# A change to a kernel

A Trainium2 kernel in raw Bass. Each change is traced through the code before it is run; then its result is given, and at the end why.

## The inputs

From the reference program:

~~~python
kernel_name = 'mk_adj_preln_d2_adj_128_95fbd6'
_drawn_inputs = setup_inputs
def setup_inputs(seed: int = 0):
    np.random.seed(seed)
    _w = jnp.asarray
    def _rec_inputs():
        import jax
        import jax.numpy as jnp
        _gk = jax.random.key(seed)
        x = -0.000929 + 1 * jax.random.normal(jax.random.fold_in(_gk, 1), (8192, 128), jnp.float32)
        _a = jax.random.bernoulli(jax.random.fold_in(_gk, 2), 0.00195312, (8192, 8192))
        _a = jnp.logical_or(_a, jnp.swapaxes(_a, -1, -2))
        _a = jnp.logical_or(_a, jnp.eye(8192, dtype=bool))
        adj = _a.astype(jnp.int32)
        return x, adj
    x, adj = _rec_inputs()
    def _L0_gnn_setup():
        import jax
        import jax.numpy as jnp
        import numpy as np
        from jax import lax
        N = 8192
        F = 128
        CHUNK = 64
        key = jax.random.key(seed)
        kx, ka = jax.random.split(key)
        X = jax.random.normal(kx, (N, F), dtype=jnp.float32)
        adj = jax.random.randint(ka, (N, N), 0, 2, dtype=jnp.int32)
        return {'X': X, 'adj': adj}
    _L0_gnn_all = _L0_gnn_setup()
    _L0_gnn_in = {k: v for k, v in _L0_gnn_all.items() if k in ()}
    del _L0_gnn_all
    def _L1_gnn_setup():
        import jax, jax.numpy as jnp
        import numpy as np
        NEG_INF = -9000000000000000.0
        ALPHA = 0.2
        key = jax.random.key(seed)
        k1, k2, k3, k4 = jax.random.split(key, 4)
        N, F_IN, H, D = (8192, 128, 4, 32)
        h = jax.random.normal(k1, (N, F_IN), dtype=jnp.float32)
        adj = jax.random.randint(k2, (N, N), 0, 2, dtype=jnp.int32)
        W = jax.random.normal(k3, (F_IN, H * D), dtype=jnp.float32) * (1.0 / np.sqrt(F_IN))
        a = jax.random.normal(k4, (1, H, 2 * D), dtype=jnp.float32)
        return {'h': h, 'adj': adj, 'W': W, 'a': a}
    _L1_gnn_all = _L1_gnn_setup()
    _L1_gnn_in = {k: v for k, v in _L1_gnn_all.items() if k in ('W', 'a', )}
    del _L1_gnn_all
    return {
        "x": x,
        "adj": adj,
        "L1_gnn_W": _L1_gnn_in["W"],
        "L1_gnn_a": _L1_gnn_in["a"],
    }
def setup_inputs(seed=0):
    import zlib
    import numpy as np
    out = dict(_drawn_inputs(seed))
    spreads = {}
    factors = {}
    for name, (base, spread) in spreads.items():
        noise = np.random.default_rng([zlib.crc32(name.encode()), seed]).standard_normal(out[name].shape)
        drawn = base * np.exp(spread * noise) if base else spread * noise
        out[name] = jnp.asarray(drawn.astype(out[name].dtype))
    for name, factor in factors.items():
        out[name] = (out[name] * factor).astype(out[name].dtype)
    return out
~~~

## The kernel

This version passes the check below. Parts that the changes do not touch are left out, as marked.

~~~python
from contextlib import ExitStack
import concourse.bass as bass
import concourse.mybir as mybir
NODES = 8192
FEAT = 128
HEADS = 4
HDIM = FEAT // HEADS
ROWS = 128
TILES = NODES // ROWS
CHUNK = 128
CHUNKS = NODES // CHUNK
SLOTS = 64
ROUNDS = SLOTS // 8
GROW = FEAT + HEADS
WINDOW = 8
PLACES = WINDOW * ROWS
LEAD = WINDOW + 2
BLOCK_ORDER = [1, 4, 2, 5, 7, 0, 6, 3]
COUNT, NODE, NODE1 = SLOTS, SLOTS + 1, SLOTS + 2
RECORD = SLOTS + 3
LEVELS = [*range(26, 46), 48, 52, 56, 60, 64]
DIGIT = 128
BLOCK = SLOTS
BLOCKS = NODES // BLOCK
EPS = 1e-5
SLOPE = 0.2
MASKED = 9.0e15
PAD_SCORE = -1.0e17
ALL = 16
def gnn_program(nc, x, adj, weight, attn, out):
    f32, bf16, i32, u32 = mybir.dt.float32, mybir.dt.bfloat16, mybir.dt.int32, mybir.dt.uint32
    ALU, ACT, AX = mybir.AluOpType, mybir.ActivationFunctionType, mybir.AxisListType
    node_table = nc.dram_tensor("node_table", (NODES + 1, FEAT), f32).ap()
    attn_table = nc.dram_tensor("attn_table", (NODES + 1, GROW), f32).ap()
    mid = nc.dram_tensor("mid", (NODES, FEAT), f32).ap()
    ctx = ExitStack()
    with ctx:
        def sb(name, shape, dt=f32):
            return ctx.enter_context(nc.sbuf_tensor(name, shape, dt))
        def ps(name, shape):
            return ctx.enter_context(nc.psum_tensor(name, shape, f32))
        def sem(name):
            return ctx.enter_context(nc.semaphore(name))
        adj_in = [sb(f"adj_in{b}", [ROWS, NODES], i32) for b in range(2)]
        keys = sb("keys", [ROWS, NODES], bf16)
        gath = [sb(f"gath{b}", [ROWS, SLOTS, GROW]) for b in range(2)]
        records = sb("records", [ROWS, TILES, RECORD], u32)
        stage = [sb(f"stage{s}", [ROWS, RECORD], u32) for s in range(4)]
        built = sb("built", [ROWS, WINDOW, RECORD])
        node_number = sb("node_number", [ROWS, TILES, 2])
        tie = sb("tie", [ROWS, WINDOW])
        sort_key = sb("sort_key", [ROWS, WINDOW])
        int_space = [sb(f"int_space{d}", [ROWS, max(CHUNKS * 8, WINDOW * RECORD)], u32) for d in range(2)]
        built_int, digit_int = (v[:, 0:WINDOW * RECORD].rearrange("p (k r) -> p k r", r=RECORD) for v in int_space)
        cand, cand_base = (v[:, 0:CHUNKS * 8].bitcast(f32).rearrange("p (c k) -> p c k", k=8) for v in int_space)
        digits = [sb(f"digits{d}", [ROWS, WINDOW, RECORD], bf16) for d in range(2)]
        standing = sb("standing", [ROWS, WINDOW])
        place_number = sb("place_number", [ROWS, PLACES], mybir.dt.int16)
        onehot = sb("onehot", [ROWS, WINDOW, PLACES], bf16)
        key_diag = onehot[:, 0:2, :].rearrange("p k n -> p (k n)").bitcast(f32).rearrange("p (k r) -> p k r", r=ROWS)
        column_number = sb("column_number", [ROWS, CHUNK], bf16)
        chunk_base = sb("chunk_base", [ROWS, CHUNKS])
        is_nb = sb("is_nb", [ROWS, SLOTS])
        square_sum = sb("square_sum", [ROWS, TILES])
        listed = sb("listed", [ROWS, TILES])
# ... lines 66 to 81 left out
        ones = sb("ones", [ROWS, ROWS])
        ident = sb("ident", [ROWS, ROWS])
        w_cat = sb("w_cat", [FEAT, FEAT + 2 * HEADS])
        w_T = sb("w_T", [FEAT, FEAT])
        a_blocks = sb("a_blocks", [FEAT, 2 * HEADS])
        pad_row = sb("pad_row", [1, GROW])
        score = sb("score", [ROWS, HEADS, SLOTS])
        prob = sb("prob", [ROWS, HEADS, SLOTS])
        peak = sb("peak", [ROWS, HEADS])
        total = sb("total", [ROWS, HEADS])
        agg = sb("agg", [ROWS, FEAT])
        neg = sb("neg", [ROWS, FEAT])
        neg_exp = sb("neg_exp", [ROWS, FEAT])
        pos = sb("pos", [ROWS, FEAT])
# ... lines 96 to 99 left out
        bad_count = sb("bad_count", [1, 1], i32)
        peak_new = sb("peak_new", [ROWS, HEADS])
        rescale = sb("rescale", [ROWS, HEADS])
        part = pos
        part_sum = sb("part_sum", [ROWS, HEADS])
        p_keys = ps("p_keys", [ROWS, PLACES])
        p_sorted = ps("p_sorted", [ROWS, WINDOW, ROWS])
# ... lines 107 to 117 left out
        pad_made = sem("pad_made")
        setup = sem("setup")
        var_made = sem("var_made")
        std_made = sem("std_made")
# ... lines 122 to 133 left out
        keys_used = sem("keys_used")
        build_step = sem("build_step")
        diag_made = sem("diag_made")
        keys_spread = sem("keys_spread")
# ... lines 138 to 148 left out
        pool_holds = sem("pool_holds")
        post_step = sem("post_step")
        tile_var = sem("tile_var")
        tile_std = sem("tile_std")
# ... lines 153 to 160 left out
        mid_stored = [sem(f"mid_stored{b}") for b in range(2)]
        check_step = sem("check_step")
        bad_row_made = sem("bad_row_made")
        bad_summed = sem("bad_summed")
# ... lines 165 to 169 left out
        out_ready = sem("out_ready")
        attn_step = sem("attn_step")
        score_made = sem("score_made")
        prob_made = sem("prob_made")
        neg_made = sem("neg_made")
        neg_exped = sem("neg_exped")
# ... lines 176 to 183 left out
        dense_free = sem("dense_free")
        dense_step = sem("dense_step")
        dense_score = sem("dense_score")
        dense_exp = sem("dense_exp")
# ... lines 188 to 192 left out
        attn_rows = attn_table[1:NODES + 1, :].rearrange("(t p) f -> t p f", p=ROWS)
        node_blocks = node_table[1:NODES + 1, :].rearrange("(c k) f -> c k f", k=BLOCK)
        attn_blocks = attn_table[1:NODES + 1, :].rearrange("(c k) f -> c k f", k=BLOCK)
        all_x = gath[0][:, 0:TILES, 0:FEAT]
        all_sq = gath[1][:, 0:TILES, 0:FEAT]
        class Tile:
            def __init__(self, v, j):
                self.v, self.j = v, j
                self.number = WINDOW * v + j
                self.half = (WINDOW // 2) * v + j // 2
                self.b, self.s, self.k = j % 2, j % 4, j % WINDOW
                self.window = v + j // WINDOW
            def plus(self, d):
                return Tile(self.v, self.j + d)
        def tile_of(rows, t):
            return rows[bass.ds(t, 1), :, :].rearrange("o p f -> (o p) f")
        def column(tensor, t):
            return tensor[:, bass.ds(t, 1), :].rearrange("p o c -> p (o c)")
        def stepper(engine, semaphore):
            count = [0]
            engine.sem_clear(semaphore)
            def step(ins):
                count[0] += 1
                ins.then_inc(semaphore, 1)
                engine.wait_ge(semaphore, count[0])
            return step
        def steps(engine, body):
            for j in range(LEAD):
                body(Tile(0, j), None)
            turns = (TILES - 2 * WINDOW) // WINDOW
            with engine.Fori(0, turns) as v:
                for j in range(WINDOW):
                    body(Tile(v, j + LEAD), Tile(v, j))
            for j in range(turns * WINDOW, TILES):
                body(Tile(0, j + LEAD) if j + LEAD < TILES else None, Tile(0, j))
        def sorted_tiles(engine, body, per_turn=WINDOW):
            with engine.Fori(0, TILES // WINDOW - 1) as v:
                for j in range(WINDOW):
                    body(Tile(v, j))
            for j in range(TILES - WINDOW, TILES):
                body(Tile(0, j))
        def level_of(slot):
            return max([level for level in LEVELS if level <= slot], default=0)
        def by_level(engine, length, levels, body):
            if len(levels) == 1:
                body(levels[0])
                return
            mid_level = len(levels) // 2
            with engine.If(length <= levels[mid_level - 1]):
                by_level(engine, length, levels[:mid_level], body)
            with engine.Else():
                by_level(engine, length, levels[mid_level:], body)
        def longest(engine, s):
            return engine.value_load(stage[s][0:1, COUNT:COUNT + 1], min_val=0, max_val=SLOTS)
        @block.sync
        def _(sp):
            sp.sem_inc(squares_done, 2)
            def load_adj(n):
                sp.wait_ge(squares_done, n.number + 1)
                sp.dma_start(adj_in[n.b][:], tile_of(adj_rows, n.number)).then_inc(adj_loaded[n.b], ALL)
# ... lines 253 to 257 left out
            for h in range(HEADS):
                for col, lo in ((h, HDIM), (HEADS + h, 0)):
                    sp.dma_start(a_blocks[h * HDIM:(h + 1) * HDIM, col:col + 1],
                                 attn[0, h, lo:lo + HDIM].unsqueeze(1)).then_inc(a_loaded, ALL)
            def turn(n, q):
                if n is not None and not (isinstance(n.v, int) and n.number + 2 >= TILES):
                    load_adj(n.plus(2))
                if q is None and n.number == 5:
                    sp.wait_ge(nodes_relued, TILES // 4)
                    sp.dma_start(node_table[1:NODES + 1, :].rearrange("(t p) f -> p t f", p=ROWS), all_x).then_inc(nodes_stored, ALL)
                if q is not None:
                    sp.wait_ge(mid_made, q.number + 1)
                    sp.dma_start(tile_of(mid_rows, q.number), mid_t[q.b][:]).then_inc(mid_stored[q.b], ALL)
# ... lines 271 to 277 left out
                def load_mid(q):
                    sp.wait_ge(out_made, q.number + 1)
                    sp.dma_start(mid_t[q.b][:], tile_of(mid_rows, q.number)).then_inc(mid_loaded[q.b], ALL)
                sorted_tiles(sp, load_mid)
            with sp.Else():
                def dense_blocks(t_all, rows_of, width):
                    with sp.Fori(0, BLOCKS // 2) as c2:
                        for b in range(2):
                            n = t_all * BLOCKS + 2 * c2 + b
                            sp.wait_ge(dense_free, n + 1)
                            src = rows_of[bass.ds(2 * c2 + b, 1), :, :].rearrange("o k f -> (o k) f")
                            sp.dma_start(gath[b][:, :, 0:width], src.unsqueeze(0).to_broadcast([ROWS, BLOCK, width])).then_inc(dense_loaded[b], ALL)
                for b in range(2):
                    sp.wait_ge(scattered[b], ALL * (1 + TILES // 2))
# ... lines 292 to 311 left out
        def _(pool):
            pool.memset(a_blocks[:], 0.0).then_inc(a_zeroed, 1)
            def numbers(tensor, pattern, base, step):
                pool.iota(tensor, pattern=pattern, base=base, channel_multiplier=step,
                          allow_small_or_imprecise_dtypes=True).then_inc(const_made, 1)
            numbers(column_number[:], [[1, CHUNK]], 1, 0)
            numbers(chunk_base[:], [[CHUNK, CHUNKS]], 0, 0)
            numbers(node_number[:], [[ROWS, TILES], [1, 2]], 0, 1)
            numbers(place_number[:], [[2, PLACES]], 1 - PLACES, 0)
# ... lines 321 to 336 left out
            def gather_row(dst, table, s, col, done):
                pool.indirect_dma_start(dst, None, table, bass.IndirectOffsetOnAxis(ap=stage[s][:, col:col + 1], axis=0)).then_inc(done, ALL)
# ... lines 339 to 359 left out
            def gather_max(q):
                pool.wait_ge(buffers_free, q.number + 1)
                pool.sem_inc(pool_holds, 1)
                pool.wait_ge(list_ready, q.number + 1)
                pool.sem_inc(pool_holds, 1)
                gather_row(x_t[q.b][:], x, q.s, NODE, gathered[q.b])
                gather(node_table, FEAT, q, gathered[q.b])
            def scatter_row(q):
                pool.wait_ge(row_made, q.number + 1)
                pool.sem_inc(pool_holds, 1)
                pool.indirect_dma_start(attn_table, bass.IndirectOffsetOnAxis(ap=stage[q.s][:, NODE1:NODE1 + 1], axis=0),
                                        row_t[q.b][:], None).then_inc(scattered[q.b], ALL)
            def turn(q):
                if not (isinstance(q.v, int) and q.number == TILES - 1):
                    gather_max(q.plus(1))
                scatter_row(q)
# ... lines 376 to 382 left out
                def gather_attn(q):
                    pool.wait_ge(attn_buffers_free, q.number + 1)
                    pool.sem_inc(pool_holds, 1)
                    pool.wait_ge(stage_ready, q.number + 1)
                    pool.sem_inc(pool_holds, 1)
                    gather(attn_table, GROW, q, attn_gathered[q.b])
                def scatter_out(q):
                    pool.wait_ge(out_ready, q.number + 1)
                    pool.sem_inc(pool_holds, 1)
                    pool.indirect_dma_start(out, bass.IndirectOffsetOnAxis(ap=stage[q.s][:, NODE:NODE + 1], axis=0),
                                            out_t[q.b][:], None).then_inc(scattered[q.b], ALL)
                def attn_turn(q):
                    if not (isinstance(q.v, int) and q.number == TILES - 1):
                        gather_attn(q.plus(1))
                    scatter_out(q)
# ... lines 398 to 412 left out
            def spread_keys(w):
                pe.wait_ge(diag_made, w + 1)
                diag = key_diag.rearrange("p k r -> p (k r)")
                for c in range(0, PLACES, 512):
                    last = nc.tensor.matmul(p_keys[:, c:c + 512], ones[:], diag[:, c:c + 512], start=True, stop=True)
                last.then_inc(keys_spread, 1)
            def sort_window(w):
                pe.wait_ge(records_made, w + 1)
                pe.wait_ge(digits_made, w + 1)
                pe.wait_ge(onehots_made, w + 1)
                terms = [(k, d) for k in range(WINDOW) for d in range(2)]
                for q, place in enumerate(BLOCK_ORDER):
                    for k, d in terms:
                        last = nc.tensor.matmul(p_sorted[:, q, 0:RECORD], onehot[:, k, place * ROWS:(place + 1) * ROWS],
                                                digits[d][:, k, :], start=(k, d) == terms[0], stop=(k, d) == terms[-1])
                last.then_inc(sorted_done, 1)
            def project(s):
                pe.wait_ge(tile_normed, s + 1)
                nc.tensor.transpose(p_T[:], normed[:], ident[:]).then_inc(transposed, 1)
                pe.wait_ge(T_copied, s + 1)
                nc.tensor.matmul(p_row[:], normed_T[:], w_cat[:], start=True, stop=True).then_inc(projected, 1)
            def turn(n, q):
                window_built = n is not None and n.k == WINDOW - 1
                if window_built:
                    spread_keys(n.window)
                if q is not None:
                    project(q.number)
                if window_built:
                    sort_window(n.window)
# ... lines 442 to 452 left out
        def _(act):
# ... lines 454 to 456 left out
            def over_tiles(body, done):
                with act.Fori(0, TILES // 4) as v:
                    for j in range(4):
                        last = body(4 * v + j)
                    last.then_inc(done, 1)
            def input_sums():
                act.wait_ge(all_x_loaded, ALL)
                over_tiles(lambda t: nc.scalar.activation(column(all_sq, t), column(all_x, t), ACT.Copy,
                                                          accum_out=sums[:, bass.ds(t, 1)]), sums_made)
            def input_variances():
                act.wait_ge(neg_mean_made, 1)
                over_tiles(lambda t: nc.scalar.activation(column(all_sq, t), column(all_x, t), ACT.Square, bias=neg_mean[:, bass.ds(t, 1)],
                                                          accum_out=var_sums[:, bass.ds(t, 1)]), var_made)
                act.wait_ge(var_made, TILES // 4)
                nc.scalar.activation(stat_r[:], var_sums[:], ACT.Sqrt, bias=eps_t[:], scale=1.0 / FEAT).then_inc(std_made, 1)
            def input_normed():
                act.wait_ge(shifts_made, 1)
                over_tiles(lambda t: nc.scalar.activation(column(all_x, t), column(all_x, t), ACT.Relu, bias=shifts[:, bass.ds(t, 1)],
                                                          scale=stat_r[:, bass.ds(t, 1)]), nodes_relued)
            def cast(n):
                act.wait_ge(adj_loaded[n.b], ALL * (n.half + 1))
                act.wait_ge(keys_used, n.number + 1)
                nc.scalar.activation(keys[:], adj_in[n.b][:], ACT.Copy).then_inc(cast_done, 1)
            def square(n):
                act.wait_ge(cast_done, n.number + 1)
                nc.scalar.activation(adj_in[n.b][:].bitcast(f32), adj_in[n.b][:], ACT.Square, bias=quarter[:],
                                     accum_out=square_sum[:, bass.ds(n.number, 1)]).then_inc(squares_done, 1)
            def sort_places(w):
                act.wait_ge(keys_spread, w + 1)
                for k in range(WINDOW):
                    last = nc.scalar.activation(onehot[:, k, :], p_keys[:], ACT.Sign, scale=-1.0, bias=sort_key[:, k:k + 1],
                                                accum_out=standing[:, k:k + 1])
                last.then_inc(standing_made, 1)
                act.wait_ge(standing_made, w + 1)
# ... lines 491 to 495 left out
            def take_records(w):
                act.wait_ge(sorted_done, w + 2)
                nc.scalar.activation(records[:, bass.ds(w * WINDOW, WINDOW), :], p_sorted[:, :, 0:RECORD],
                                     ACT.Copy).then_inc(records_made, 1)
            def norm_and_row(t, s, b, stored, value):
                act.wait_ge(tile_var, s + 1)
                nc.scalar.activation(std[:], mean_var[:, 1:2], ACT.Sqrt, bias=eps_t[:]).then_inc(tile_std, 1)
                act.wait_ge(shift_made, s + 1)
                nc.scalar.activation(normed[:], mid_t[b][:], ACT.Relu, bias=shift[:], scale=rstd[:]).then_inc(tile_normed, 1)
                act.wait_ge(transposed, s + 1)
                nc.scalar.activation(normed_T[:], p_T[:], ACT.Copy).then_inc(T_copied, 1)
                act.wait_ge(projected, s + 1)
                act.wait_ge(stored, value)
                nc.scalar.activation(row_t[b][:], p_row[:, 0:GROW], ACT.Copy)
                nc.scalar.activation(column(src_score, t), p_row[:, GROW:], ACT.Copy).then_inc(row_made, 1)
            def join_weights():
                act.wait_ge(wT_done, 1)
                nc.scalar.activation(w_T[:], p_w[:], ACT.Copy).then_inc(wT_copied, 1)
                act.wait_ge(wa_done, 1)
                act.wait_ge(weights_loaded, ALL)
                nc.scalar.activation(w_cat[:, FEAT:], p_a, ACT.Copy).then_inc(w_ready, 1)
# ... lines 517 to 519 left out
            def turn(n, q):
                more = n is not None and not (isinstance(n.v, int) and n.number + 1 >= TILES)
                if more:
                    cast(n.plus(1))
                if q is None and n.number in meanwhile:
                    meanwhile[n.number]()
                if q is not None:
                    norm_and_row(q.number, q.number, q.b, scattered[q.b], ALL * (q.half + 1))
                if n is not None and n.k == WINDOW - 1:
                    sort_places(n.window)
                if more:
                    square(n.plus(1))
                if n is not None and n.k == WINDOW - 1:
                    take_records(n.window)
            steps(act, turn)
            act.wait_ge(verdict, 1)
            bad_rows = act.value_load(bad_count[0:1, 0:1], min_val=0, max_val=ROWS)
            def elu_exp(t):
                act.wait_ge(neg_made, t + 1)
                nc.scalar.activation(neg_exp[:], neg[:], ACT.Exp).then_inc(neg_exped, 1)
            with act.If(bad_rows == 0):
                with act.Fori(0, TILES) as t:
                    act.wait_ge(score_made, t + 1)
                    nc.scalar.activation(prob[:], score[:], ACT.Exp).then_inc(prob_made, 1)
                    elu_exp(t)
            with act.Else():
                act.sem_inc(dense_row_stored, ALL)
                for b in range(2):
                    act.wait_ge(scattered[b], ALL * (1 + TILES // 2))
                with act.Fori(0, TILES) as t:
                    norm_and_row(t, t + TILES, 0, dense_row_stored, ALL * (t + 1))
                with act.Fori(0, TILES) as t:
                    with act.Fori(0, BLOCKS) as c:
                        act.wait_ge(dense_score, t * BLOCKS + c + 1)
                        nc.scalar.activation(prob[:], score[:], ACT.Exp)
                        nc.scalar.activation(rescale[:], peak[:], ACT.Exp).then_inc(dense_exp, 1)
                    elu_exp(t)
        @block.vector
        def _(dve):
            V = nc.vector
            dve.sem_inc(buffers_free, 2)
            dve.sem_inc(sorted_done, 1)
            for b in range(2):
                dve.sem_inc(mid_stored[b], ALL)
            step = stepper(dve, setup)
            step(V.memset(score[:], 0.0))
            dve.wait_ge(const_made, 10)
            def input_means():
                dve.wait_ge(sums_made, TILES // 4)
                V.tensor_scalar(neg_mean[:], sums[:], -1.0 / FEAT, None, ALU.mult).then_inc(neg_mean_made, 1)
            def input_shifts():
                step = stepper(dve, setup)
                dve.wait_ge(std_made, 1)
                step(V.reciprocal(stat_r[:], stat_r[:]))
                V.tensor_tensor(shifts[:], neg_mean[:], stat_r[:], ALU.mult).then_inc(shifts_made, 1)
            def build(n):
                step = stepper(dve, build_step)
                dve.wait_ge(cast_done, n.number + 1)
                by_chunk = keys[:].rearrange("p (c n) -> p c n", n=CHUNK)
                step(V.tensor_tensor(by_chunk, by_chunk,
                                     column_number[:].unsqueeze(1).to_broadcast([ROWS, CHUNKS, CHUNK]), ALU.mult))
                for c in range(CHUNKS):
                    last = V.max(cand[:, c, :], by_chunk[:, c, :])
                last.then_inc(keys_used, 1)
                dve.wait_ge(keys_used, n.number + 2)
                base_b = chunk_base[:].unsqueeze(2).to_broadcast([ROWS, CHUNKS, 8])
                step(V.scalar_tensor_tensor(cand_base, cand, 0.0, base_b, ALU.is_gt, ALU.mult))
                step(V.tensor_tensor(cand, cand, cand_base, ALU.add))
                flat = cand.rearrange("p c k -> p (c k)")
                for r in range(ROUNDS):
                    eight = built[:, n.k, 8 * r:8 * r + 8]
                    step(V.max(eight, flat))
                    if r < ROUNDS - 1:
                        step(V.match_replace(flat, eight, flat, 0.0))
                step(V.tensor_scalar(is_nb[:], built[:, n.k, 0:SLOTS], 0.0, 0.0, ALU.is_gt, ALU.add,
                                     accum_out=built[:, n.k, COUNT:COUNT + 1]))
            def rank_window(w):
                step = stepper(dve, build_step)
                first = w * WINDOW
                V.tensor_copy(listed[:, bass.ds(first, WINDOW)], built[:, :, COUNT])
                V.tensor_copy(built[:, :, NODE:NODE1 + 1], node_number[:, bass.ds(first, WINDOW), :])
                step(V.scalar_tensor_tensor(sort_key[:], built[:, :, COUNT], float(PLACES), tie[:], ALU.mult, ALU.add))
                dve.wait_ge(sorted_done, w + 1)
                V.tensor_tensor(key_diag, ident[:].unsqueeze(1).to_broadcast([ROWS, WINDOW, ROWS]),
                                sort_key[:].unsqueeze(2).to_broadcast([ROWS, WINDOW, ROWS]), ALU.mult).then_inc(diag_made, 1)
                step(V.tensor_copy(built_int, built[:]))
                for d, bits in enumerate((NODES * 2 - DIGIT, DIGIT - 1)):
                    step(V.tensor_scalar(digit_int, built_int, bits, None, ALU.bitwise_and))
                    step(V.tensor_copy(digits[d][:], digit_int))
                dve.sem_inc(digits_made, 1)
            def stage_record(q):
                dve.wait_ge(records_made, q.window + 2)
                if not (isinstance(q.v, int) and q.number < 4):
                    dve.wait_ge(scattered[q.b], ALL * q.half)
                V.tensor_copy(stage[q.s][:], column(records, q.number)).then_inc(list_ready, 1)
            def post(s, b, stored_before, step):
                dve.wait_ge(mid_stored[b], stored_before)
                V.tensor_tensor(mid_t[b][:], x_t[b][:], nb_max[:], ALU.add).then_inc(mid_made, 1)
                dve.wait_ge(mid_made, s + 1)
                step(V.bn_stats(bn[:], mid_t[b][:]))
                V.bn_aggr(mean_var[:], bn[:]).then_inc(tile_var, 1)
                dve.wait_ge(tile_std, s + 1)
                step(V.reciprocal(rstd[:], std[:]))
                V.scalar_tensor_tensor(shift[:], mean_var[:, 0:1], -1.0, rstd[:], ALU.mult, ALU.mult).then_inc(shift_made, 1)
            expected = [dve.alloc_register(f"expected{b}") for b in range(2)]
            for b in range(2):
                dve.reg_mov(expected[b], 0)
            def landed(b, done, dmas):
                dve.reg_add(expected[b], expected[b], ALL * dmas)
                dve.wait_ge(done, dve.snap(expected[b]))
                dve.sem_inc(dve_holds, 1)
            def maximum(q):
                step = stepper(dve, post_step)
                dve.wait_ge(list_ready, q.number + 1)
                dve.sem_inc(dve_holds, 1)
                length = longest(dve, q.s)
                def with_slots(slots):
                    landed(q.b, gathered[q.b], slots + 1)
                    V.tensor_reduce(nb_max[:], gath[q.b][:, 0:slots, 0:FEAT].rearrange("p k f -> p f k"),
                                    AX.X, ALU.max).then_inc(max_made, 1)
                by_level(dve, length, LEVELS, with_slots)
                dve.wait_ge(max_made, q.number + 1)
                post(q.number, q.b, ALL * (q.half + 1), step)
                dve.wait_ge(mid_made, q.number + 1)
                dve.sem_inc(buffers_free, 1)
            def turn(n, q):
# ... lines 646 to 649 left out
                if q is None:
# ... lines 651 to 654 left out
                    if n.number == WINDOW:
                        for j in range(2):
                            stage_record(Tile(0, j))
                    return
                if not (isinstance(q.v, int) and q.number + 2 >= TILES):
                    stage_record(q.plus(2))
                maximum(q)
            steps(dve, turn)
            step = stepper(dve, check_step)
            dve.wait_ge(squares_done, TILES + 2)
            step(V.tensor_scalar(bad[:], listed[:], 0.5, NODES / 16, ALU.mult, ALU.add))
            step(V.tensor_tensor(bad[:], bad[:], square_sum[:], ALU.not_equal))
            step(V.tensor_scalar(empty[:], listed[:], 0.0, None, ALU.is_equal))
            step(V.tensor_tensor(bad[:], bad[:], empty[:], ALU.max))
            step(V.tensor_reduce(bad_row[:], bad[:], AX.X, ALU.max))
            dve.sem_inc(bad_row_made, 1)
            dve.wait_ge(bad_summed, 1)
# ... lines 672 to 674 left out
            def finish(t, b, step, stored, value):
                step(V.reciprocal(total[:], total[:]))
                agg_h = agg[:].rearrange("p (h d) -> p h d", h=HEADS)
                step(V.tensor_tensor(agg_h, agg_h, total[:].unsqueeze(2).to_broadcast([ROWS, HEADS, HDIM]), ALU.mult))
                V.tensor_scalar(neg[:], agg[:], 0.0, None, ALU.min).then_inc(neg_made, 1)
                step(V.scalar_tensor_tensor(pos[:], agg[:], 0.0, mid_t[b][:], ALU.max, ALU.add))
                dve.wait_ge(neg_exped, t + 1)
                dve.wait_ge(stored, value)
                return V.scalar_tensor_tensor(out_t[b][:], neg_exp[:], -1.0, pos[:], ALU.add, ALU.add)
            def scores(t, b, slots, step):
                dst = gath[b][:, 0:slots, FEAT:GROW].rearrange("p k h -> p h k")
                e = score[:, :, 0:slots]
                step(V.tensor_tensor(e, dst, column(src_score, t).unsqueeze(2).to_broadcast([ROWS, HEADS, slots]), ALU.add))
                step(V.scalar_tensor_tensor(e, e, SLOPE, e, ALU.mult, ALU.max))
            def weigh(b, slots, step, into):
                g = gath[b][:, 0:slots, 0:FEAT]
                w = prob[:, :, 0:slots].rearrange("p h k -> p k h").unsqueeze(3).to_broadcast([ROWS, slots, HEADS, HDIM])
                g_h = g.rearrange("p k (h d) -> p k h d", h=HEADS)
                step(V.tensor_tensor(g_h, g_h, w, ALU.mult))
                return V.tensor_reduce(into[:], g.rearrange("p k f -> p f k"), AX.X, ALU.add)
            with dve.If(bad_rows == 0):
                dve.sem_inc(attn_buffers_free, 2)
                for b in range(2):
                    dve.reg_mov(expected[b], 0)
                def stage_list(q):
                    dve.wait_ge(scattered[q.b], ALL * (TILES // 2 + q.half))
                    V.tensor_copy(stage[q.s][:], column(records, q.number)).then_inc(stage_ready, 1)
                def attend(q):
                    t, b = q.number, q.b
                    dve.wait_ge(stage_ready, t + 1)
                    dve.sem_inc(dve_holds, 1)
                    length = longest(dve, q.s)
                    def with_slots(slots):
                        step = stepper(dve, attn_step)
                        landed(b, attn_gathered[b], slots)
                        e = score[:, :, 0:slots]
                        scores(t, b, slots, step)
                        step(V.tensor_reduce(peak[:], e, AX.X, ALU.max))
                        V.tensor_tensor(e, e, peak[:].unsqueeze(2).to_broadcast([ROWS, HEADS, slots]), ALU.subtract).then_inc(score_made, 1)
                        dve.wait_ge(prob_made, t + 1)
                        V.tensor_reduce(total[:], prob[:, :, 0:slots], AX.X, ALU.add)
                        weigh(b, slots, step, agg).then_inc(agg_made, 1)
                    by_level(dve, length, LEVELS, with_slots)
                    dve.wait_ge(agg_made, t + 1)
                    dve.sem_inc(attn_buffers_free, 1)
                    step = stepper(dve, attn_step)
                    dve.wait_ge(mid_loaded[b], ALL * (q.half + 1))
                    finish(t, b, step, scattered[b], ALL * (1 + TILES // 2 + q.half)).then_inc(out_ready, 1)
                    dve.wait_ge(out_ready, t + 1)
                    dve.sem_inc(out_made, 1)
                for b in range(2):
                    dve.wait_ge(scattered[b], ALL * (1 + TILES // 2))
                for j in range(2):
                    stage_list(Tile(0, j))
                def attn_turn(q):
                    if not (isinstance(q.v, int) and q.number + 2 >= TILES):
                        stage_list(q.plus(2))
                    attend(q)
                sorted_tiles(dve, attn_turn)
            with dve.Else():
                mask = adj_in[0][:].bitcast(f32)
                dve.sem_inc(dense_free, 2)
                dve.sem_inc(dense_mask_free, 1)
                dve.sem_inc(dense_out_stored, ALL)
                with dve.Fori(0, TILES) as t:
                    step = stepper(dve, dense_step)
                    dve.wait_ge(dense_adj_loaded, ALL * (t + 1))
                    step(V.tensor_scalar(mask, adj_in[0][:], 0.0, None, ALU.not_equal))
                    step(V.memset(nb_max[:], 0.0))
                    with dve.Fori(0, BLOCKS // 2) as c2:
                        for b in range(2):
                            step = stepper(dve, dense_step)
                            dve.wait_ge(dense_loaded[b], ALL * (t * (BLOCKS // 2) + c2 + 1))
                            g = gath[b][:, :, 0:FEAT]
                            m = mask[:, bass.ds((2 * c2 + b) * BLOCK, BLOCK)].unsqueeze(2).to_broadcast([ROWS, BLOCK, FEAT])
                            step(V.tensor_tensor(g, g, m, ALU.mult))
                            step(V.tensor_reduce(part[:], g.rearrange("p k f -> p f k"), AX.X, ALU.max))
                            step(V.tensor_tensor(nb_max[:], nb_max[:], part[:], ALU.max))
                            dve.sem_inc(dense_free, 1)
                    step = stepper(dve, post_step)
                    dve.wait_ge(dense_x_loaded, ALL * (t + 1))
                    post(t + TILES, 0, ALL * (1 + TILES // 2 + t), step)
                    dve.sem_inc(dense_mask_free, 1)
                agg_h = agg[:].rearrange("p (h d) -> p h d", h=HEADS)
                with dve.Fori(0, TILES) as t:
                    step = stepper(dve, dense_step)
                    dve.wait_ge(dense_adj_loaded, ALL * (t + 1 + TILES))
                    step(V.tensor_scalar(mask, adj_in[0][:], 0.0, None, ALU.is_gt))
                    step(V.memset(peak_new[:], -3.0e38))
                    step(V.memset(total[:], 0.0))
                    step(V.memset(agg[:], 0.0))
                    with dve.Fori(0, BLOCKS // 2) as c2:
                        for b in range(2):
                            step = stepper(dve, dense_step)
                            n = t * BLOCKS + 2 * c2 + b
                            dve.wait_ge(dense_loaded[b], ALL * (t * (BLOCKS // 2) + c2 + 1 + TILES * (BLOCKS // 2)))
                            m1 = mask[:, bass.ds((2 * c2 + b) * BLOCK, BLOCK)]
                            scores(t, b, BLOCK, step)
                            step(V.tensor_tensor(score[:], score[:], m1.unsqueeze(1).to_broadcast([ROWS, HEADS, BLOCK]), ALU.mult))
                            step(V.tensor_scalar(is_nb[:], m1, -1.0, MASKED, ALU.add, ALU.mult))
                            step(V.tensor_tensor(score[:], score[:], is_nb[:].unsqueeze(1).to_broadcast([ROWS, HEADS, BLOCK]), ALU.add))
                            step(V.tensor_copy(peak[:], peak_new[:]))
                            step(V.tensor_reduce(part_sum[:], score[:], AX.X, ALU.max))
                            step(V.tensor_tensor(peak_new[:], peak[:], part_sum[:], ALU.max))
                            step(V.tensor_tensor(peak[:], peak[:], peak_new[:], ALU.subtract))
                            V.tensor_tensor(score[:], score[:], peak_new[:].unsqueeze(2).to_broadcast([ROWS, HEADS, BLOCK]),
                                            ALU.subtract).then_inc(dense_score, 1)
                            dve.wait_ge(dense_exp, n + 1)
                            step(V.tensor_reduce(part_sum[:], prob[:], AX.X, ALU.add))
                            step(V.tensor_tensor(total[:], total[:], rescale[:], ALU.mult))
                            step(weigh(b, BLOCK, step, part))
                            step(V.tensor_tensor(total[:], total[:], part_sum[:], ALU.add))
                            step(V.tensor_tensor(agg_h, agg_h, rescale[:].unsqueeze(2).to_broadcast([ROWS, HEADS, HDIM]), ALU.mult))
                            step(V.tensor_tensor(agg[:], agg[:], part[:], ALU.add))
                            dve.sem_inc(dense_free, 1)
                    dve.wait_ge(mid_loaded[0], ALL * (t + 1))
# ... lines 791 to 793 left out
def kernel(x, adj, L1_gnn_W, L1_gnn_a):
    import numpy as np
    import concourse.bacc as bacc
    from concourse.bass_utils import run_bass_kernel_spmd
    arrays = {"x": np.asarray(x), "adj": np.asarray(adj), "weight": np.asarray(L1_gnn_W), "attn": np.asarray(L1_gnn_a)}
    nc = bacc.Bacc("TRN2", target_bir_lowering=False, num_devices=1)
    args = [nc.dram_tensor(n, a.shape, mybir.dt.from_np(a.dtype), kind="ExternalInput").ap() for n, a in arrays.items()]
    out = nc.dram_tensor("out", (NODES, FEAT), mybir.dt.float32, kind="ExternalOutput").ap()
    gnn_program(nc, *args, out)
    return run_bass_kernel_spmd(nc, [arrays], core_ids=[0]).results[0]["out"]
~~~

## The check

Each version is built for the chip and then run in the instruction-level simulator with its race detector on. The run must end, and the outputs must be finite and agree with the reference within bounds. A version can fail by a data race, a semaphore race, a deadlock, NaN or inf, wrong values, a read of memory that it has not written, or a refusal by the build. The simulator fills memory that was never written with NaN and refuses most reads of bytes that still belong to an earlier tile.

## Change 1, to the kernel above

~~~diff
--- before.py
+++ after.py
@@ -10,7 +10,7 @@
 CHUNK = 128
 CHUNKS = NODES // CHUNK
 SLOTS = 64
-ROUNDS = SLOTS // 8
+PICKS = 2 * (SLOTS // 8) - 1
 GROW = FEAT + HEADS
 WINDOW = 8
 PLACES = WINDOW * ROWS
@@ -52,7 +52,7 @@
         sort_key = sb("sort_key", [ROWS, WINDOW])
         int_space = [sb(f"int_space{d}", [ROWS, max(CHUNKS * 8, WINDOW * RECORD)], u32) for d in range(2)]
         built_int, digit_int = (v[:, 0:WINDOW * RECORD].rearrange("p (k r) -> p k r", r=RECORD) for v in int_space)
-        cand, cand_base = (v[:, 0:CHUNKS * 8].bitcast(f32).rearrange("p (c k) -> p c k", k=8) for v in int_space)
+        cands = [v[:, 0:CHUNKS * 8].bitcast(f32).rearrange("p (c k) -> p c k", k=8) for v in int_space]
         digits = [sb(f"digits{d}", [ROWS, WINDOW, RECORD], bf16) for d in range(2)]
         standing = sb("standing", [ROWS, WINDOW])
         place_number = sb("place_number", [ROWS, PLACES], mybir.dt.int16)
@@ -85,8 +85,9 @@
         w_T = sb("w_T", [FEAT, FEAT])
         a_blocks = sb("a_blocks", [FEAT, 2 * HEADS])
         pad_row = sb("pad_row", [1, GROW])
-        score = sb("score", [ROWS, HEADS, SLOTS])
-        prob = sb("prob", [ROWS, HEADS, SLOTS])
+        space = sb("space", [ROWS, max(CHUNKS * 8, 2 * HEADS * SLOTS)])
+        cand_base = space[:, 0:CHUNKS * 8].rearrange("p (c k) -> p c k", k=8)
+        score, prob = (space[:, d * HEADS * SLOTS:(d + 1) * HEADS * SLOTS].rearrange("p (h k) -> p h k", h=HEADS) for d in range(2))
         peak = sb("peak", [ROWS, HEADS])
         total = sb("total", [ROWS, HEADS])
         agg = sb("agg", [ROWS, FEAT])
@@ -208,14 +209,18 @@
             return rows[bass.ds(t, 1), :, :].rearrange("o p f -> (o p) f")
         def column(tensor, t):
             return tensor[:, bass.ds(t, 1), :].rearrange("p o c -> p (o c)")
-        def stepper(engine, semaphore):
-            count = [0]
-            engine.sem_clear(semaphore)
-            def step(ins):
-                count[0] += 1
-                ins.then_inc(semaphore, 1)
-                engine.wait_ge(semaphore, count[0])
-            return step
+        class Chain:
+            def __init__(self, engine, semaphore):
+                self.engine, self.semaphore, self.count = engine, semaphore, 0
+                engine.sem_clear(semaphore)
+            def did(self, ins):
+                self.count += 1
+                ins.then_inc(self.semaphore, 1)
+            def wait(self):
+                self.engine.wait_ge(self.semaphore, self.count)
+            def __call__(self, ins):
+                self.did(ins)
+                self.wait()
         def steps(engine, body):
             for j in range(LEAD):
                 body(Tile(0, j), None)
@@ -540,7 +545,7 @@
             with act.If(bad_rows == 0):
                 with act.Fori(0, TILES) as t:
                     act.wait_ge(score_made, t + 1)
-                    nc.scalar.activation(prob[:], score[:], ACT.Exp).then_inc(prob_made, 1)
+                    nc.scalar.activation(prob, score, ACT.Exp).then_inc(prob_made, 1)
                     elu_exp(t)
             with act.Else():
                 act.sem_inc(dense_row_stored, ALL)
@@ -551,7 +556,7 @@
                 with act.Fori(0, TILES) as t:
                     with act.Fori(0, BLOCKS) as c:
                         act.wait_ge(dense_score, t * BLOCKS + c + 1)
-                        nc.scalar.activation(prob[:], score[:], ACT.Exp)
+                        nc.scalar.activation(prob, score, ACT.Exp)
                         nc.scalar.activation(rescale[:], peak[:], ACT.Exp).then_inc(dense_exp, 1)
                     elu_exp(t)
         @block.vector
@@ -561,40 +566,48 @@
             dve.sem_inc(sorted_done, 1)
             for b in range(2):
                 dve.sem_inc(mid_stored[b], ALL)
-            step = stepper(dve, setup)
-            step(V.memset(score[:], 0.0))
             dve.wait_ge(const_made, 10)
             def input_means():
                 dve.wait_ge(sums_made, TILES // 4)
                 V.tensor_scalar(neg_mean[:], sums[:], -1.0 / FEAT, None, ALU.mult).then_inc(neg_mean_made, 1)
             def input_shifts():
-                step = stepper(dve, setup)
+                step = Chain(dve, setup)
                 dve.wait_ge(std_made, 1)
                 step(V.reciprocal(stat_r[:], stat_r[:]))
                 V.tensor_tensor(shifts[:], neg_mean[:], stat_r[:], ALU.mult).then_inc(shifts_made, 1)
+            def pick(n, i, step):
+                flat = cands[n.b].rearrange("p c k -> p (c k)")
+                eight = built[:, n.k, i // 2 * 8:i // 2 * 8 + 8]
+                step.wait()
+                step.did(V.match_replace(flat, eight, flat, 0.0) if i % 2 else V.max(eight, flat))
+            def count(n):
+                return V.tensor_scalar(is_nb[:], built[:, n.k, 0:SLOTS], 0.0, 0.0, ALU.is_gt, ALU.add,
+                                       accum_out=built[:, n.k, COUNT:COUNT + 1])
             def build(n):
-                step = stepper(dve, build_step)
+                step = Chain(dve, build_step)
+                cand = cands[n.b]
                 dve.wait_ge(cast_done, n.number + 1)
                 by_chunk = keys[:].rearrange("p (c n) -> p c n", n=CHUNK)
                 step(V.tensor_tensor(by_chunk, by_chunk,
                                      column_number[:].unsqueeze(1).to_broadcast([ROWS, CHUNKS, CHUNK]), ALU.mult))
                 for c in range(CHUNKS):
+                    if n.k > 0 and c % (CHUNKS // PICKS) == 0 and c // (CHUNKS // PICKS) < PICKS:
+                        pick(n.plus(-1), c // (CHUNKS // PICKS), step)
                     last = V.max(cand[:, c, :], by_chunk[:, c, :])
                 last.then_inc(keys_used, 1)
                 dve.wait_ge(keys_used, n.number + 2)
                 base_b = chunk_base[:].unsqueeze(2).to_broadcast([ROWS, CHUNKS, 8])
                 step(V.scalar_tensor_tensor(cand_base, cand, 0.0, base_b, ALU.is_gt, ALU.mult))
+                if n.k > 0:
+                    step.did(count(n.plus(-1)))
                 step(V.tensor_tensor(cand, cand, cand_base, ALU.add))
-                flat = cand.rearrange("p c k -> p (c k)")
-                for r in range(ROUNDS):
-                    eight = built[:, n.k, 8 * r:8 * r + 8]
-                    step(V.max(eight, flat))
-                    if r < ROUNDS - 1:
-                        step(V.match_replace(flat, eight, flat, 0.0))
-                step(V.tensor_scalar(is_nb[:], built[:, n.k, 0:SLOTS], 0.0, 0.0, ALU.is_gt, ALU.add,
-                                     accum_out=built[:, n.k, COUNT:COUNT + 1]))
+                if n.k == WINDOW - 1:
+                    for i in range(PICKS):
+                        pick(n, i, step)
+                    step.wait()
+                    step(count(n))
             def rank_window(w):
-                step = stepper(dve, build_step)
+                step = Chain(dve, build_step)
                 first = w * WINDOW
                 V.tensor_copy(listed[:, bass.ds(first, WINDOW)], built[:, :, COUNT])
                 V.tensor_copy(built[:, :, NODE:NODE1 + 1], node_number[:, bass.ds(first, WINDOW), :])
@@ -629,7 +642,7 @@
                 dve.wait_ge(done, dve.snap(expected[b]))
                 dve.sem_inc(dve_holds, 1)
             def maximum(q):
-                step = stepper(dve, post_step)
+                step = Chain(dve, post_step)
                 dve.wait_ge(list_ready, q.number + 1)
                 dve.sem_inc(dve_holds, 1)
                 length = longest(dve, q.s)
@@ -660,7 +673,7 @@
                     stage_record(q.plus(2))
                 maximum(q)
             steps(dve, turn)
-            step = stepper(dve, check_step)
+            step = Chain(dve, check_step)
             dve.wait_ge(squares_done, TILES + 2)
             step(V.tensor_scalar(bad[:], listed[:], 0.5, NODES / 16, ALU.mult, ALU.add))
             step(V.tensor_tensor(bad[:], bad[:], square_sum[:], ALU.not_equal))
@@ -696,6 +709,8 @@
                 dve.sem_inc(attn_buffers_free, 2)
                 for b in range(2):
                     dve.reg_mov(expected[b], 0)
+                step = Chain(dve, attn_step)
+                step(V.memset(score, 0.0))
                 def stage_list(q):
                     dve.wait_ge(scattered[q.b], ALL * (TILES // 2 + q.half))
                     V.tensor_copy(stage[q.s][:], column(records, q.number)).then_inc(stage_ready, 1)
@@ -705,7 +720,7 @@
                     dve.sem_inc(dve_holds, 1)
                     length = longest(dve, q.s)
                     def with_slots(slots):
-                        step = stepper(dve, attn_step)
+                        step = Chain(dve, attn_step)
                         landed(b, attn_gathered[b], slots)
                         e = score[:, :, 0:slots]
                         scores(t, b, slots, step)
@@ -717,7 +732,7 @@
                     by_level(dve, length, LEVELS, with_slots)
                     dve.wait_ge(agg_made, t + 1)
                     dve.sem_inc(attn_buffers_free, 1)
-                    step = stepper(dve, attn_step)
+                    step = Chain(dve, attn_step)
                     dve.wait_ge(mid_loaded[b], ALL * (q.half + 1))
                     finish(t, b, step, scattered[b], ALL * (1 + TILES // 2 + q.half)).then_inc(out_ready, 1)
                     dve.wait_ge(out_ready, t + 1)
@@ -737,13 +752,13 @@
                 dve.sem_inc(dense_mask_free, 1)
                 dve.sem_inc(dense_out_stored, ALL)
                 with dve.Fori(0, TILES) as t:
-                    step = stepper(dve, dense_step)
+                    step = Chain(dve, dense_step)
                     dve.wait_ge(dense_adj_loaded, ALL * (t + 1))
                     step(V.tensor_scalar(mask, adj_in[0][:], 0.0, None, ALU.not_equal))
                     step(V.memset(nb_max[:], 0.0))
                     with dve.Fori(0, BLOCKS // 2) as c2:
                         for b in range(2):
-                            step = stepper(dve, dense_step)
+                            step = Chain(dve, dense_step)
                             dve.wait_ge(dense_loaded[b], ALL * (t * (BLOCKS // 2) + c2 + 1))
                             g = gath[b][:, :, 0:FEAT]
                             m = mask[:, bass.ds((2 * c2 + b) * BLOCK, BLOCK)].unsqueeze(2).to_broadcast([ROWS, BLOCK, FEAT])
@@ -751,13 +766,13 @@
                             step(V.tensor_reduce(part[:], g.rearrange("p k f -> p f k"), AX.X, ALU.max))
                             step(V.tensor_tensor(nb_max[:], nb_max[:], part[:], ALU.max))
                             dve.sem_inc(dense_free, 1)
-                    step = stepper(dve, post_step)
+                    step = Chain(dve, post_step)
                     dve.wait_ge(dense_x_loaded, ALL * (t + 1))
                     post(t + TILES, 0, ALL * (1 + TILES // 2 + t), step)
                     dve.sem_inc(dense_mask_free, 1)
                 agg_h = agg[:].rearrange("p (h d) -> p h d", h=HEADS)
                 with dve.Fori(0, TILES) as t:
-                    step = stepper(dve, dense_step)
+                    step = Chain(dve, dense_step)
                     dve.wait_ge(dense_adj_loaded, ALL * (t + 1 + TILES))
                     step(V.tensor_scalar(mask, adj_in[0][:], 0.0, None, ALU.is_gt))
                     step(V.memset(peak_new[:], -3.0e38))
@@ -765,22 +780,22 @@
                     step(V.memset(agg[:], 0.0))
                     with dve.Fori(0, BLOCKS // 2) as c2:
                         for b in range(2):
-                            step = stepper(dve, dense_step)
+                            step = Chain(dve, dense_step)
                             n = t * BLOCKS + 2 * c2 + b
                             dve.wait_ge(dense_loaded[b], ALL * (t * (BLOCKS // 2) + c2 + 1 + TILES * (BLOCKS // 2)))
                             m1 = mask[:, bass.ds((2 * c2 + b) * BLOCK, BLOCK)]
                             scores(t, b, BLOCK, step)
-                            step(V.tensor_tensor(score[:], score[:], m1.unsqueeze(1).to_broadcast([ROWS, HEADS, BLOCK]), ALU.mult))
+                            step(V.tensor_tensor(score, score, m1.unsqueeze(1).to_broadcast([ROWS, HEADS, BLOCK]), ALU.mult))
                             step(V.tensor_scalar(is_nb[:], m1, -1.0, MASKED, ALU.add, ALU.mult))
-                            step(V.tensor_tensor(score[:], score[:], is_nb[:].unsqueeze(1).to_broadcast([ROWS, HEADS, BLOCK]), ALU.add))
+                            step(V.tensor_tensor(score, score, is_nb[:].unsqueeze(1).to_broadcast([ROWS, HEADS, BLOCK]), ALU.add))
                             step(V.tensor_copy(peak[:], peak_new[:]))
-                            step(V.tensor_reduce(part_sum[:], score[:], AX.X, ALU.max))
+                            step(V.tensor_reduce(part_sum[:], score, AX.X, ALU.max))
                             step(V.tensor_tensor(peak_new[:], peak[:], part_sum[:], ALU.max))
                             step(V.tensor_tensor(peak[:], peak[:], peak_new[:], ALU.subtract))
-                            V.tensor_tensor(score[:], score[:], peak_new[:].unsqueeze(2).to_broadcast([ROWS, HEADS, BLOCK]),
+                            V.tensor_tensor(score, score, peak_new[:].unsqueeze(2).to_broadcast([ROWS, HEADS, BLOCK]),
                                             ALU.subtract).then_inc(dense_score, 1)
                             dve.wait_ge(dense_exp, n + 1)
-                            step(V.tensor_reduce(part_sum[:], prob[:], AX.X, ALU.add))
+                            step(V.tensor_reduce(part_sum[:], prob, AX.X, ALU.add))
                             step(V.tensor_tensor(total[:], total[:], rescale[:], ALU.mult))
                             step(weigh(b, BLOCK, step, part))
                             step(V.tensor_tensor(total[:], total[:], part_sum[:], ALU.add))
~~~

### Trace

1. Hunks in order.
- `ROUNDS` (8) becomes `PICKS` = 2*8-1 = 15.
- `cand`/`cand_base` over `int_space[0]`/`int_space[1]` become `cands[0]`/`cands[1]` over the same two tensors.
- `score` and `prob` become halves of a new `space`; `cand_base` moves into `space`.
- `stepper` becomes class `Chain` with `did`, `wait` and a call doing both.
- ScalarE's Exp calls take `prob` and `score` as access patterns.
- VectorE: the initial `memset(score)` and its `setup` chain go.
- `pick` and `count` are new; `build` spreads the previous tile's selection through its own 64 chunk maxima.
- A `memset(score, 0.0)` on `attn_step` is added in the sparse branch.
- The rest renames `stepper` to `Chain` and drops `[:]`.

2. Sizes. `CHUNKS * 8` = 512 and `2 * HEADS * SLOTS` = 512, so `space` is 2048 bytes per partition. The removed `score` and `prob` were 4*64*4 = 1024 bytes each, 2048 together, so there is no growth. `score` is elements 0:256, `prob` 256:512, `cand_base` 0:512. `int_space` still holds max(512, 536) words.

3. `Chain` against `stepper`. The call increments the count, attaches the increment and waits for the full count, as before. With `did` alone, could a later wait be met by the wrong increments? Every wait asks for all increments issued since the clear, so it can only pass when each has arrived. A clear is safe if the previous chain ended in a wait. `build` for k<7 ends with `step(V.tensor_tensor(cand, cand, cand_base, ALU.add))`, for k=7 with `step(count(n))`, and `rank_window` with `step(V.tensor_copy(digits[d][:], digit_int))`. All wait before the next clear of `build_step`.

4. Which picks run. `CHUNKS // PICKS` = 4. The condition holds at c = 0, 4, ..., 56, giving i = 0..14; c = 60 gives 15 and is refused. Even i: `V.max` into columns 8*(i//2), so i=14 fills 56:64. Odd i: `match_replace` with the same eight, i=13 using columns 48:56. That is 8 maxima and 7 replacements, matching the old rounds.

5. First trips. Tile 0 (k=0, b=0): multiply, 64 maxima into `cands[0]`, base, add. No picks. Tile 1 (k=1, b=1): multiply counts 1; at c=0 `pick(tile 0, 0)` reads `cands[0]`, whose add was waited for in tile 0's build. Meanwhile `V.max(cand[:, c, :], ...)` writes `cands[1]`, another tensor. Pick 1 at c=4 first does `step.wait()` for count 2, so it sees the eight values. Each later pick waits for its predecessor; the count reaches 16 after pick 14.

6. Does the selection finish before its count? After the loop, `step(V.scalar_tensor_tensor(cand_base, ...))` waits for 17, which covers pick 14. Only then `step.did(count(n.plus(-1)))` reads columns 0:64 of `built`. The add follows at once: it touches `cand` and `cand_base`, while `count` touches `built` and `is_nb`, which are disjoint. The add's wait for 19 covers both.

7. Are the chunk maxima complete when the base instruction reads them? The Trainium skill's page on VectorE warns that a same-engine read-after-write needs a semaphore. `last` is c=63, carries `keys_used`, and `dve.wait_ge(keys_used, n.number + 2)` precedes the base. ScalarE and VectorE queues are strict FIFO by the skill's PSUM page, and the extra waits only add order. Picks do not read `keys`, so releasing `keys` there to ScalarE exposes nothing.

8. Reuse of a candidate buffer. Tile 2 writes `cands[0]` in its maxima. Its last reader, tile 0's pick 13 (write) and 14 (read), was covered by tile 1's wait for 17. Parity is kept across the loop edge: j=7 builds tile 17 (b=1), the next turn's j=0 builds 18 (b=0) and picks `plus(-1)`, j=9, b=1, k=1. At the Fori's start tile 10 has k=2 and picks tile 9, built in the lead loop. The last Fori tile is 5*8+17 = 57; tile 58 (k=2) picks 57, and 63 has k=7.

9. Window end. Tile 7 (b=1) picks tile 6 from `cands[0]`, then does its own 15 picks on `cands[1]` after the add's wait, then `step.wait()` and `step(count(n))`. Could `rank_window` destroy live candidates, since `built_int` is `int_space[0]` and `digit_int` is `int_space[1]`? Both buffers are exhausted by then. The next k=0 and k=1 builds write them after the waits on the `digits` copies. Their k=0 build makes no pick, so nothing reads the integers as candidates. The call site of `build` and `rank_window` in `turn` is left out; both are unchanged names, and completing all eight tiles inside tile 7's build keeps the old contract.

10. `built` row k is now written one build later. Its previous window's readers in `rank_window` are the `listed` copy, the sort key and the `built_int` copy, followed by waited steps on the same FIFO. Row 0 is next written in the k=1 build. `maximum(q)`, running between builds, touches `nb_max`, `mid_t` and statistics, not `built`, `cands` or `space`.

11. `space` aliases. Do `score` and `prob` get used while `cand_base` is live? `cand_base` is used only in `build`, ending with the waited add, before the branches. In the sparse branch ScalarE Exp reads all 64 slots, though `scores` writes only `0:slots`. Without a memset after the builds, columns above `slots` would hold chunk bases up to 8064, and Exp would overflow. `step(V.memset(score, 0.0))` overwrites all 256 elements and is waited for before any `score_made`. ScalarE writes `prob` only after `act.wait_ge(score_made, t + 1)`. Later stale columns are old finite scores minus a peak, exactly as earlier.

12. Dense branch: no memset. `scores(t, b, BLOCK, step)` with BLOCK = 64 writes every element of `score` before it is read, and ScalarE fills `prob` before the sum. Closed by full width.

13. `attn_step`: the memset's chain waits for 1, then `with_slots` clears it. `setup` is still cleared inside `input_shifts` before use, and `wait_ge(const_made, 10)` remains. All operands are fp32 SBUF at partition 0, so no quadrant mismatch arises. `score[:, :, 0:slots]` on an access pattern is ordinary slicing.

14. Weighing. No ordering gap, lost value or unwritten read was found. The riskiest new accesses are tile 7's buffers being reused by `rank_window`, closed by `step(count(n))`, and Exp over unwritten-by-`scores` columns, closed by `step(V.memset(score, 0.0))`. The forecast is a pass; the remainder of doubt lies in left-out lines that may use old names.

Verdict before the run: it passes the check (chance of passing: 90 in 100).

### Result

The version passed the check.

## Why change 1 passed

A near version failed with a data race:

~~~text
RaceCondition: Single-core race (core 0)
READ(built) without proper synchronization with prior op WRITE(built) which is DVE instruction #139, but this READ is only synchronized with DVE instructions through #134.
Prior Instruction I-14779 : DVE Max wait:S[build_step]>=15 out=[dt.float32@built_set+56:[[536, 128], [1, 8]]] in=[dt.float32@int_space0_set:[[536, 128], [1, 512]]]  update:S[build_step]++1
[cut]
~~~

From that version to this one:

~~~diff
--- before.py
+++ after.py
@@ -581,7 +581,7 @@
                 step.wait()
                 step.did(V.match_replace(flat, eight, flat, 0.0) if i % 2 else V.max(eight, flat))
-            def count(n, step):
-                step(V.tensor_scalar(is_nb[:], built[:, n.k, 0:SLOTS], 0.0, 0.0, ALU.is_gt, ALU.add,
-                                     accum_out=built[:, n.k, COUNT:COUNT + 1]))
+            def count(n):
+                return V.tensor_scalar(is_nb[:], built[:, n.k, 0:SLOTS], 0.0, 0.0, ALU.is_gt, ALU.add,
+                                       accum_out=built[:, n.k, COUNT:COUNT + 1])
             def build(n):
                 step = Chain(dve, build_step)
@@ -596,9 +596,9 @@
                     last = V.max(cand[:, c, :], by_chunk[:, c, :])
                 last.then_inc(keys_used, 1)
-                if n.k > 0:
-                    count(n.plus(-1), step)
                 dve.wait_ge(keys_used, n.number + 2)
                 base_b = chunk_base[:].unsqueeze(2).to_broadcast([ROWS, CHUNKS, 8])
                 step(V.scalar_tensor_tensor(cand_base, cand, 0.0, base_b, ALU.is_gt, ALU.mult))
+                if n.k > 0:
+                    step.did(count(n.plus(-1)))
                 step(V.tensor_tensor(cand, cand, cand_base, ALU.add))
                 if n.k == WINDOW - 1:
@@ -606,5 +606,5 @@
                         pick(n, i, step)
                     step.wait()
-                    count(n, step)
+                    step(count(n))
             def rank_window(w):
                 step = Chain(dve, build_step)
~~~

The easiest break is tile n-1's count. Its columns 56:64 come from pick 14, a `V.max` issued at c=56 of tile n's loop with `step.did`, which only increments. Pick 14 first waits for 15 (the multiply and picks 0 to 13) and then raises the semaphore to 16, but no later pick waits for it.

In the passing version `step(V.scalar_tensor_tensor(cand_base, ...))` waits for 17, so pick 14 has finished before `step.did(count(n.plus(-1)))` reads `built`. Count is the 18th increment. It shares no bytes with the add, whose wait for 19 covers it.

The near version issued count between the chunk maxima and `dve.wait_ge(keys_used, n.number + 2)`. The message fits: the writer, #139, waits for 15 and writes eight elements at offset 56. Synchronization reached #134, pick 13, with four chunk maxima between. The reader is not named, but count is the first read of those columns after pick 14, and it is the only instruction that the repair moves.

The rule behind the message: on VectorE a read after a write by the same engine needs a wait or an explicit drain between them; the Trainium skill's VectorE page says that the pipeline flush does not make data visible. At k = 7 a `step.wait()` already stood before count. What a chip would return in the near version was not run.

The trace in hindsight. Step 6 decided it, with the correct 17 and 19; the 16 is in step 5.

Step 10, "`built` row k is now written one build later", is false for row 7, which is picked and counted in its own build.

Step 11, "chunk bases up to 8064", is false for `score`: elements 0:256 hold chunks 0 to 31, so at most 31 * 128 = 3968. The overflow argument survives.

Step 13, "All operands are fp32 SBUF", is false: `keys`, read by the chunk maxima, is bf16.

Step 14 ranked other places as riskiest and passed over the wait for 17 that the near version lacks before count.

The pass settles the doubt about old names in left-out lines for build and simulator. Steps 9 and 13 touch left-out lines.

To carry over. When a chain is split so that some instructions increment without waiting and are interleaved with other work, find the wait that covers the last such increment and check that it stands before the first reader of that result, even on the same VectorE queue.
